# A change to a kernel

A Trainium2 kernel in Tile. Each change is traced through the code before it is run; then its result is given, and at the end why.

## The inputs

From the reference program:

~~~python
kernel_name = 'mk_adj_preln_d4_adj_128_3893f7'
~~~

The reference program's inputs, by name, type and shape:

~~~text
x: float32 [2708, 128]
adj: float32 [2708, 2708]
L1_gnn_msg_w: float32 [128, 256]
L1_gnn_msg_b: float32 [128]
L1_gnn_upd_w: float32 [128, 256]
L1_gnn_upd_b: float32 [128]
L1_gnn_ln_w: float32 [128]
L1_gnn_ln_b: float32 [128]
L2_gnn_W_msg: float32 [128, 128]
L2_gnn_b_msg: float32 [128]
L2_gnn_W_ih: float32 [384, 128]
L2_gnn_W_hh: float32 [384, 128]
L2_gnn_b_ih: float32 [384]
L2_gnn_b_hh: float32 [384]
L3_gnn_ff0_w: float32 [2, 128, 128]
L3_gnn_ff1_w: float32 [2, 128, 128]
L3_gnn_attn_w: float32 [2, 256]
L3_gnn_g1: float32 [128]
L3_gnn_b1: float32 [128]
L3_gnn_g2: float32 [128]
L3_gnn_b2: float32 [128]
~~~

## The kernel

This version passes the check below. Parts that the changes do not touch are left out, as marked.

~~~python
from contextlib import ExitStack
import concourse.bass as bass
import concourse.tile as tile
from concourse import mybir
from concourse._compat import with_exitstack
from concourse.masks import make_identity
F32 = mybir.dt.float32
BF16 = mybir.dt.bfloat16
AF = mybir.ActivationFunctionType
ALU = mybir.AluOpType
AX = mybir.AxisListType
U16 = mybir.dt.uint16
# ... lines 13 to 16 left out
N = 2708
D = 128
NT = (N + P - 1) // P
# ... lines 20 to 31 left out
GROUPS = [(t, min(4, NT - t)) for t in range(0, NT, 4)]
# ... lines 33 to 38 left out
def listed_layers(ctx: ExitStack, tc: tile.TileContext, x, adj, w, out, flag):
# ... lines 40 to 99 left out
    def turn(dst, p, rows, k, first=0, copy=None):
        for q in range(k):
            m = size(first + q)
            nc.tensor.transpose(p[:, q * P : q * P + m], rows(q)[0:m, :], ident[0:m, 0:m])
# ... lines 104 to 125 left out
    before = keep.tile([P, P], BF16, name="before")
# ... lines 127 to 155 left out
    def turn_rows(g):
        t, k = GROUPS[g]
        c, n = span(t, k)
        turn(hT[:, c : c + n], bank("p_h1"), lambda q: h[:, t + q, :], k, t, nc.scalar.copy)
    def blocks_of(g):
        return 4 * g, min(4, NB - 4 * g)
    def destinations(g):
# ... lines 163 to 176 left out
    def split_destinations(g):
# ... lines 178 to 218 left out
    sump = l0.enter_context(tc.tile_pool(name="l0p", bufs=4, space=PSUM))
# ... lines 220 to 222 left out
    LAST = len(GROUPS) - 1
# ... lines 224 to 227 left out
    def load_cut(c, s):
        g0, gk = GROUPS[s]
        lo, hi = window(c)
        if c < LAST:
# ... lines 232 to 243 left out
    def mask_near(c, s):
# ... lines 245 to 247 left out
        for n in range(g0, g0 + gk):
            m = size(n)
            for b in near_blocks(n):
# ... lines 251 to 254 left out
                p = lastp if c == LAST else marked
                v = nears[n, b] = p.tile([P, JB], F32, name=f"near{n}_{b}" if c == LAST else "near")
# ... lines 257 to 261 left out
    def list_cut(c, s, n):
        m = size(n)
        lo = window(c)[0]
        units = []
        for b in range(4 * c, min(4 * c + 4, NB)):
            if b in near_blocks(n):
                units.append((b, nears.pop((n, b))[0:m, 0 : width(b)]))
            elif n < LATER:
                units.insert(0, (b, cuts[c, s][0:m, n - GROUPS[s][0], b * JB - lo : b * JB - lo + width(b)]))
        for k in range(0, len(units), 2):
            for b, v in units[k : k + 2]:
                nc.vector.max(val[0:m, n, b, :], v)
            for b, v in units[k : k + 2]:
                nc.vector.max_index(col[0:m, n, b, :], val[0:m, n, b, :], v)
# ... lines 276 to 287 left out
                sump.tile([P, CH], F32, name="sums")[:, 0 : 2 * (D + 1)].rearrange("p (q d) -> p q d", q=2)
# ... lines 289 to 297 left out
                )
        todo = list(range(g0, g0 + gk))
        js = list(range(t0, t0 + tk))
        turns = [js[q : q + 2] for q in range(0, tk, 2)] if gk < 4 == tk else [[j] for j in js]
        for js in turns:
            p = turnp.tile([P, CH], F32, name="p_T")
            k, n = size(js[0]), len(js)
            for i, j in enumerate(js):
                for q in range(gk):
                    m, e = size(g0 + q), j * P - lo
                    nc.tensor.transpose(
                        p[0:k, i * iw + q * P : i * iw + q * P + m], a[0:m, q, e : e + k], ident[0:m, 0:m]
                    )
            aT = turned.tile([P, CH], F32, name="aT")
            nc.scalar.copy(aT[0:k, 0 : n * iw], p[0:k, 0 : n * iw])
            write_one()
            written.append((
                adjT[0:k, js[0] : js[0] + n, i0 : i0 + iw], aT[0:k, 0 : n * iw].rearrange("p (j i) -> p j i", j=n)
            ))
            if c > 0 and todo and gk == 4:
                products(todo.pop(0))
        for n in todo:
            products(n)
        if c == s:
            for q in range(gk):
                m = size(g0 + q)
                e = (g0 + q) * P - lo
                dg = marked.tile([P, P], F32, name="dg", bufs=2)
                nc.gpsimd.tensor_tensor(dg[0:m, 0:m], a[0:m, q, e : e + m], ident[0:m, 0:m], ALU.mult)
                nc.scalar.activation(
                    dg[0:m, 0:m], dg[0:m, 0:m], AF.Copy, accum_out=own[0:m, g0 + q : g0 + q + 1]
                )
    def invert(g):
        t, k = GROUPS[g]
        r = inv[:, t : t + k]
        for b in range(0, k, 2):
            sums = last_sums if g == LAST else accs[g][b // 2]
            nc.vector.reciprocal(r[:, b : b + 2], sums[:, :, D])
        nc.vector.tensor_scalar(lim[:, 0:k], r, FMAX, None, ALU.min)
        nc.vector.scalar_tensor_tensor(r, r, FMAX, lim[:, 0:k], op0=ALU.is_le, op1=ALU.mult)
    def sums_of(g, q):
        return (last_sums if g == LAST else accs[g][q // 2])[:, q % 2, 0:D]
    def spread(g):
        t, k = GROUPS[g]
        part_x = pool.tile([P, 4, D], F32, bufs=1, name="part_x")
        for q in range(k):
            nc.scalar.activation(part_x[:, q, :], sums_of(g, q), AF.Identity, scale=inv[:, t + q : t + q + 1])
        nc.gpsimd.tensor_tensor(xs[:, t : t + k, :], xs[:, t : t + k, :], part_x[:, 0:k, :], ALU.add)
    def enter(g):
        t, k = GROUPS[g]
        invert(g)
        for q in range(k):
            m = size(t + q)
            nc.vector.scalar_tensor_tensor(
                xs[0:m, t + q, :], sums_of(g, q)[0:m, :], inv[0:m, t + q : t + q + 1], xs[0:m, t + q, :],
                op0=ALU.mult, op1=ALU.add,
            )
        state["m", g] = moments(tiles_of(xs, t, k), "n1")
    def rows(g):
        t, k = GROUPS[g]
        scale_rows(tiles_of(h, t, k), tiles_of(xs, t, k), *factors(*state.pop(("m", g))), AF.Relu)
    ordered.enter_context(tc.manual_schedule())
    load_cut(0, 0)
    load_rest()
    for s in range(1, RING):
        load_cut(0, s)
    nc.vector.tensor_scalar(offdiag, ident, -1.0, 1.0, ALU.mult, ALU.add)
    nc.gpsimd.memset(last_sums, 1.0)
    nc.gpsimd.memset(h0[:, :, D], 1.0)
    state["m", -1] = moments(tiles_of(xs, 0, 4), "n0")
    for q in range(2):
        nc.gpsimd.memset(wheres[q], 0.0)
    order = [(c, s) for c in range(LAST) for s in range(len(GROUPS))]
    mask_near(0, 0)
    for i, (c, s) in enumerate(order):
        g0, gk = GROUPS[s]
        list_cut(c, s, g0)
        if i == 0:
            scale_rows(
                [h0[:, q, 0:D] for q in range(4)], tiles_of(xs, 0, 4), *factors(*state.pop(("m", -1))), AF.Relu
# ... lines 378 to 384 stand in the diff
        if i > 0 and i - 1 + RING < len(order):
            load_cut(*order[i - 1 + RING])
        if c == LAST - 2:
            load_cut(LAST, s)
        if i == 0:
            sum_rows(*GROUPS[1])
        work_cut(c, s)
        if c == 0:
            for stage, g in (
                ((sum_rows, 2), (sum_squares, 1), (sum_rows, 3), (sum_squares, 2), (normal_rows, 1)),
                ((sum_rows, 4), (sum_squares, 3), (normal_rows, 2)),
                ((sum_rows, 5), (sum_squares, 4), (normal_rows, 3)),
                ((sum_squares, 5), (normal_rows, 4)),
                ((normal_rows, 5),),
# ... lines 399 to 417 stand in the diff
        if (c, s) == (0, 3):
            nc.sync.dma_start(msg_wT, w["msg_wT"])
            nc.sync.dma_start(upd_wT, w["upd_wT"])
            for v, name in ((upd_b, "upd_b"), (ln_w, "ln_w"), (ln_b, "ln_b"), (msg_b, "msg_b")):
                nc.sync.dma_start(v, w[name].partition_broadcast(P))
        if (c, s) == (2, 3):
            W_msgT, W_ihT, W_hhT = load(late, "W_msgT"), load(late, "W_ihT"), load(late, "W_hhT")
            b_msg, b_ih, b_hh = load_columns(late, "b_msg"), load_columns(late, "b_ih"), load_columns(late, "b_hh")
            ff0T, ff0, ff1T = load(late, "ff0T"), load(late, "ff0"), load(late, "ff1T")
            attn = load_columns(late, "attn")
# ... lines 428 to 434 stand in the diff
    for q, k in ((0, P), (1, TAIL)):
        nc.scalar.copy(last_sums[0:k, q, :], accs[LAST][0][0:k, q, :])
    for s in range(len(GROUPS)):
        mask_near(LAST, s)
    l0.close()
    gate_b = late.tile([P, 2], F32, name="gate_b")
    half_b = late.tile([P, 1], F32, name="half_b")
    NX = 2 * D + 4
    w_x = late.tile([P, NX], F32, name="w_x")
    def late_weights():
        nc.vector.tensor_tensor(gate_b, b_ih[:, 0:2], b_hh[:, 0:2], ALU.add)
        nc.vector.tensor_scalar(gate_b, gate_b, 0.5, None, ALU.mult)
        nc.vector.tensor_scalar(half_b, b_hh[:, 2:3], 0.5, None, ALU.mult)
        nc.vector.tensor_copy(w_x[:, 0 : 2 * D], ff0T)
        for k in range(2):
            p = bank("p_w")[:, 0:2]
            nc.tensor.matmul(p, ff0[:, k, :], attn[:, 2 * k : 2 * k + 2], start=True, stop=True)
            nc.vector.tensor_copy(w_x[:, 2 * D + k : 2 * D + k + 1], p[:, 1:2])
            nc.vector.tensor_copy(w_x[:, 2 * D + 2 + k : 2 * D + 3 + k], p[:, 0:1])
    with (
        tc.tile_pool(name="l1i", bufs=2, reuse_waits="tile") as work,
        tc.tile_pool(name="l1w", bufs=1, reuse_waits="tile") as once,
        tc.tile_pool(name="l1s", bufs=4, reuse_waits="tile") as selpool,
        tc.tile_pool(name="l1b", bufs=3, reuse_waits="tile") as three,
        tc.tile_pool(name="l1y", bufs=2, space=PSUM, reuse_waits="tile") as ypool,
        tc.tile_pool(name="l1m", bufs=2, space=PSUM, reuse_waits="tile") as mpool,
        tc.tile_pool(name="l1p", bufs=1, space=PSUM, reuse_waits="tile") as acc,
        tc.tile_pool(name="l1r", bufs=1, space=PSUM, reuse_waits="tile") as rpool,
    ):
        def split(dst, src, rest):
            nc.scalar.copy(dst[0], src)
            nc.vector.tensor_tensor(rest, src, dst[0], ALU.subtract)
            nc.scalar.copy(dst[1], rest)
            nc.gpsimd.tensor_tensor(dst[2], rest, dst[1], ALU.subtract)
        def count_rows(t):
            some = work.tile([P, NB, S], BF16, name="some")
            nc.vector.tensor_scalar(some, val[:, t, :, :], 0.0, None, ALU.is_gt)
            with nc.allow_low_precision("counts up to 8"):
                nc.vector.reduce_sum(rows_n[:, t, :], some, AX.X)
        def compare(dst, numbers, op):
            n = numbers.shape[1]
            nc.vector.tensor_tensor(
                dst.rearrange("p b (x r) -> p b x r", r=R),
                count_h.rearrange("p (x r) -> p x r", r=R).unsqueeze(1).to_broadcast([P, n, P // R, R]),
                numbers.unsqueeze(2).to_broadcast([P, n, P // R, R]),
                op,
            )
        def load_late(t):
            units = late_blocks[(t - 1) * AT_ONCE : t * AT_ONCE] if t > 0 else []
            if not units:
                return
            cols = work.tile([P, WIDE, JB], F32, name="cols_a")
            state["late", t] = []
            for i, (n, b) in enumerate(units):
                m, k = size(n), width(b)
                nc.sync.dma_start(cols[0:m, i, 0:k], adj[n * P : n * P + m, b * JB : b * JB + k])
                state["late", t].append((n, b, cols[0:m, i, 0:k]))
        def list_late(t):
            units = state.pop(("late", t), [])
            for n, b, a in units:
                nc.vector.max(val[0 : size(n), n, b, :], a)
            for n, b, a in units:
                nc.vector.max_index(col[0 : size(n), n, b, :], val[0 : size(n), n, b, :], a)
        WIDE_AT = (len(late_blocks) + AT_ONCE - 1) // AT_ONCE + 1
        pieces = [(b, min(WIDE, NB - 1 - b)) for b in range(0, NB - 1, WIDE)]
        def load_wide():
            cols = state["wide"] = work.tile([P, WIDE, JB], F32, name="cols_a")
            for i, (b, k) in enumerate(pieces):
                nc.sync.dma_start(
                    cols[i * TAIL : (i + 1) * TAIL, 0:k, :],
                    adj[FULL * P : N, b * JB : (b + k) * JB].rearrange("r (b e) -> r b e", e=JB),
                )
        def list_wide():
            cols = state.pop("wide")
            tops = once.tile([P, WIDE, S], F32, name="tops")
            tops_at = once.tile([P, WIDE, S], U16, name="tops_at")
            rows_of = [TAIL * sum(k > q for b, k in pieces) for q in range(WIDE)]
            for q, m in enumerate(rows_of):
                nc.vector.max(tops[0:m, q, :], cols[0:m, q, :])
            for q, m in enumerate(rows_of):
# ... lines 515 to 520 left out
        def rank(t):
# ... lines 522 to 525 left out
        def describe(t):
# ... lines 527 to 531 left out
        def select_rows(t):
# ... lines 533 to 544 left out
                st["line"] = work.tile([P, HP], F32, name="line")
# ... lines 546 to 558 left out
            slot = work.tile([P, NB], F32, name="slot")
# ... lines 560 to 611 left out
        def columns(t):
# ... lines 613 to 707 left out
        def update(g, step):
# ... lines 709 to 723 left out
            rows = tiles_of(u, 0, k)
            if step == 1:
                nc.scalar.activation(u[:, 0:k, :], u[:, 0:k, :], AF.Gelu)
            if step == 2:
                nc.vector.tensor_tensor(u[:, 0:k, :], u[:, 0:k, :], h[:, t : t + k, :], ALU.add)
                ups[g].append(moments(rows, "n1u"))
            if step in (3, 6):
                ups[g].append(factors(*ups[g].pop()))
            if step == 4:
                scale_rows(rows, rows, *ups[g].pop(), AF.Identity)
                for v, op in ((ln_w, ALU.mult), (ln_b, ALU.add)):
                    nc.gpsimd.tensor_tensor(u[:, 0:k, :], u[:, 0:k, :], v.unsqueeze(1).to_broadcast([P, k, D]), op)
            if step == 5:
                nc.vector.tensor_tensor(xs[:, t : t + k, :], xs[:, t : t + k, :], u[:, 0:k, :], ALU.add)
                ups[g].append(moments(tiles_of(xs, t, k), "n2"))
            if step == 7:
                scale_rows(tiles_of(h, t, k), tiles_of(xs, t, k), *ups[g].pop(), AF.Relu)
                ups.pop(g)
        def updates(t):
            for g, (first, k) in enumerate(GROUPS):
                step = t - (first + k + 1)
                if 0 <= step < STEPS:
                    update(g, step)
        GB = (NB + 3) // 4
        def period(t, between=()):
            now, c, b, a = (0 <= t + q < NT for q in range(4))
            last = 0 <= t - 1 < NT
            if c and not between:
                put_values(t + 1)
            for k in range(GB):
                for step in between[k : k + 1]:
                    step()
                if now:
                    combine(t, k)
                if k == 0 and c:
                    pass_on(t + 1)
                if k == 1 and a:
                    rank(t + 3)
                if k == 1 and last:
                    gather(t - 1, GB - 2)
                elif k in (3, 5) and now:
                    gather(t, k - 3)
                if now:
                    activate(t, k)
                if k == 1 and last:
                    gather(t - 1, GB - 1)
                    close_tile(t - 1)
                elif k in (3, 5) and now:
                    gather(t, k - 2)
                if k == 1:
                    if now and t % 2 == 0 and t + 2 < NT:
                        project(t // 2 + 1)
                    for g, (first, n) in enumerate(GROUPS):
                        if t == first + n + 1:
                            mix(g)
                if k in (1, 2) and b:
                    fetch(t + 2, k - 1)
                if k == 1 and a:
                    describe(t + 3)
                if k == 2:
                    if now and t % 2 == 0 and t + 2 < NT:
                        sources(t // 2 + 1)
                    if a:
                        select_rows(t + 3)
                    if now and t + 4 < NT:
                        count_rows(t + 4)
                    updates(t)
                if k > 0 and c:
                    put_more(t + 1, k)
                if k == 3 and c:
                    columns(t + 1)
                if k == 3 and b:
                    place(t + 2)
                if k == 4 and a:
                    finish_rows(t + 3)
                if k == 4:
                    load_late(t + 1)
                    if t + 1 == WIDE_AT:
                        load_wide()
                if k == GB - 1:
                    list_late(t)
                    if t == WIDE_AT:
                        list_wide()
        def fetch_both(t):
            for half in range(2):
                fetch(t, half)
# ... lines 810 to 817 stand in the diff
                nc.vector.reduce_sum(rows_n[:, 1:4, :], some4, AX.X)
        def close_lists(_):
# ... lines 820 to 832 stand in the diff
        putpool = puts.enter_context(tc.tile_pool(name="l1q", bufs=2, reuse_waits="tile"))
        for step, n in ((put_values, 0), (put_rest, 0), (finish_rows, 2)):
            step(n)
        if True:
            period(0)
            for t in range(1, NT + 1):
                period(t)
            for t in range(NT + 1, NT + 1 + STEPS):
                updates(t)
        ordered.close()
        puts.close()
        over = fix.tile([P, 2], F32, name="over1")
        many = once.tile([P, NT, NB], BF16, tag="picked", name="many")
        nc.vector.tensor_tensor(many, ends, rows_n, ALU.add)
        nc.vector.tensor_scalar(many, many, float(E), None, ALU.is_gt)
        nc.vector.reduce_sum(over[:, 0:1], many, AX.XY)
        nc.vector.tensor_scalar(many, val[:, :, :, S - 1], 0.0, None, ALU.is_gt)
        nc.vector.reduce_sum(over[:, 1:2], many, AX.XY)
        nc.vector.tensor_tensor(flag, over[:, 0:1], over[:, 1:2], ALU.add)
    lists.close()
    l3 = ctx.enter_context(tc.tile_pool(name="l3", bufs=1))
    h3 = l3.tile([P, NT, D], F32, name="h3")
    mask = l3.tile([P, NT, N], U8, name="mask")
    hv = l3.tile([P, NT, 2, D + 1], F32, name="hv")
    lift = l3.tile([P, NT, 2], F32, name="lift")
    row = l3.tile([P, 2, N], F32, name="row")
    score = l3.tile([P, NT, 4], F32, name="score")
    nc.gpsimd.memset(score[:, NT - 1, :], 0.0)
    nc.gpsimd.memset(hv[:, NT - 1, :, :], 0.0)
    nc.gpsimd.memset(lift[:, NT - 1, :], 0.0)
    nc.gpsimd.memset(mask[:, NT - 1, :], 0)
    ident_8 = l3.tile([P, P], U8, name="ident_8")
    nc.vector.tensor_copy(ident_8, ident)
    PIECE = 5
    below = l3.tile([P, 3 * len(GROUPS) * ((NT + PIECE - 1) // PIECE)], F32, name="below")
    nc.gpsimd.memset(below, 0.0)
    looked = []
    RUNS = ((0, 3), (3, 8), (11, 8), (19, 3))
    MOST = 8
    accs = ctx.enter_context(tc.tile_pool(name="l23p", bufs=1, space=PSUM))
    clock = [0.0]
    following = []
    def follow(steps):
        following.append([steps, clock[0]])
    def spend(units):
        clock[0] += units
    def advance():
        for f in list(following):
            while f[1] <= clock[0]:
                wait = next(f[0], None)
                if wait is None:
                    following.remove(f)
                    break
                f[1] = clock[0] + wait
    ready = set()
    padded = []
    def weigh(run, unit, pool):
        c, n = span(*run)
        j, k = divmod(unit, 2)
        wt = pool.tile([P, n], F32, name="wt") if n == run[1] * P else padded[unit % len(padded)]
        nc.vector.scalar_tensor_tensor(
            wt[:, 0:n], row[:, k, c : c + n], lift[:, j, k : k + 1], mask[:, j, c : c + n],
            op0=ALU.max, op1=ALU.mult,
        )
        return wt
    def products(run, numbers, pool, ahead, before=None):
        banks = None
        wts = []
        units = 2 * NT
        touched = set()
        for u in range(units + ahead):
            if u < units:
                while u // 2 not in ready:
                    spend(0.5)
                    advance()
                wts.append(weigh(run, u, pool))
            v = u - ahead
            if v < 0:
                continue
            if v == 0:
# ... lines 913 to 935 left out
        sums = [banks[s // 3][:, s % 3, :] for s in range(2 * rn)]
# ... lines 937 to 945 left out
    def evacuate(run, banks):
# ... lines 947 to 953 left out
        while s < 2 * rn:
# ... lines 955 to 958 left out
            elif s + k - 1 in tails:
# ... lines 960 to 965 left out
    def close(run, sums, first):
# ... lines 967 to 980 left out
        rows = tiles_of(att, 0, n)
        mv = moments(rows, "n4")
        yield 4.5
        scale_rows(rows, rows, *factors(*mv), AF.Identity)
# ... lines 985 to 1019 left out
    def close_run(run, sums, apart=9):
# ... lines 1021 to 1200 left out
def dense_layers(ctx: ExitStack, tc: tile.TileContext, x, adj, w, out):
# ... lines 1202 to 1243 left out
    def layer_norm(dst, src, groups, relu=False, gain=None, shift=None):
        with tc.tile_pool(name="ln", bufs=1) as pool:
# ... lines 1246 to 1264 left out
            elif gain is None:
# ... lines 1266 to 1270 left out
    def rows_to_T(dst, rows):
        for t0 in range(0, NT, 4):
            p = bank("p_rT")
            ts_ = range(t0, min(t0 + 4, NT))
            for k, t in enumerate(ts_):
                nc.tensor.transpose(p[:, k * P : k * P + size(t)], rows[0 : size(t), t, :], ident[0 : size(t), 0 : size(t)])
# ... lines 1277 to 1289 left out
    layer_norm(h, xs, NT, relu=True)
# ... lines 1291 to 1323 left out
    layer_norm(h, xs, NT, relu=True)
    with tc.tile_pool(name="l1", bufs=1) as keep:
# ... lines 1326 to 1337 left out
        with (
            tc.tile_pool(name="l1a", bufs=1) as apool,
            tc.tile_pool(name="l1s", bufs=2) as spool,
            tc.tile_pool(name="l1r", bufs=3) as rpool,
            tc.tile_pool(name="l1g", bufs=3) as gpool,
            tc.tile_pool(name="l1p", bufs=2, space=PSUM) as bpool,
        ):
            for t in range(NT):
# ... lines 1346 to 1353 left out
                for r0 in range(0, m, 4):
                    rows = rpool.tile([P, N], BF16, name="rows")
                    for q in range(4):
                        nc.sync.dma_start(rows[32 * q : 32 * q + 3, :], parts[r0 + q : r0 + q + 1, :, :])
                    for q in range(4):
# ... lines 1359 to 1361 left out
                        for s in range(2):
                            b = bpool.tile([P, 3 * CH], F32, name="b")
                            for c in range(0, HALF, CH):
                                n = min(CH, HALF - c)
                                nc.tensor.matmul(
                                    b[:, c : c + n],
                                    ones[32 * q : 32 * q + 3, :],
                                    rows[32 * q : 32 * q + 3, s * HALF + c : s * HALF + c + n],
# ... lines 1370 to 1388 left out
        layer_norm(u, u, NT, gain=ln_w, shift=ln_b)
        nc.vector.tensor_tensor(xs, xs, u, ALU.add)
    layer_norm(h, xs, NT, relu=True)
# ... lines 1392 to 1449 left out
    layer_norm(h, xs, NT, relu=True)
# ... lines 1451 to 1611 left out
~~~

## The check

Each version is built for the chip and then run in the instruction-level simulator with its race detector on. The run must end, and the outputs must be finite and agree with the reference within bounds. A version can fail by a data race, a semaphore race, a deadlock, NaN or inf, wrong values, a read of memory that it has not written, or a refusal by the build. The simulator fills memory that was never written with NaN and refuses most reads of bytes that still belong to an earlier tile. Tile gives a tile its slot at its first write; tiles of one tag take their slots in the order in which the code first writes them, while other ready work may be reordered; a deadlock over slots is found when the kernel is built.

## Change 1, to the kernel above

~~~diff
--- before.py
+++ after.py
@@ -378,7 +378,8 @@
             )
         for n in range(g0 + 1, g0 + gk):
             list_cut(c, s, n)
-        if c > 0 and s == 0:
+        off = 1 if c < LAST - 1 else 0
+        if c > 0 and s == off:
             invert(c - 1)
         if i + 1 < len(order):
             mask_near(*order[i + 1])
@@ -399,19 +400,19 @@
                 (),
             )[s]:
                 stage(h0, *GROUPS[g]) if stage is normal_rows else stage(*GROUPS[g])
-        elif s == 1:
+        elif s == 1 + off:
             spread(c - 1)
-        elif s == 2:
+        elif s == 2 + off:
             sum_rows(*GROUPS[c - 1])
-        elif s == 3:
+        elif s == 3 + off:
             sum_squares(*GROUPS[c - 1])
-        elif s == 4:
+        elif s == 4 + off:
             normal_rows(h, *GROUPS[c - 1])
-        elif s == 5:
-            turn_rows(c - 1)
         if c > 1 and s == 0:
+            turn_rows(c - 2)
+        if c > 1 and s == 1:
             destinations(c - 2)
-        if c > 1 and s == 2:
+        if c > 1 and s == 3:
             split_destinations(c - 2)
         if c == LAST - 1 and s > 0:
             work_cut(LAST, s - 1)
@@ -428,7 +429,12 @@
             gain1, shift1, gain2, shift2 = (load_columns(late, v) for v in ("g1", "b1", "g2", "b2"))
             nc.gpsimd.tensor_copy(src_self[:, 0, :], msg_wT[:, 0, :])
             nc.gpsimd.tensor_tensor(src_self[:, 1, :], msg_wT[:, 0, :], msg_wT[:, 1, :], ALU.add)
+    def list_last(n):
+        list_cut(LAST, n // 4, n)
+    for n in range(4):
+        list_last(n)
     enter(LAST - 1)
+    turn_rows(LAST - 2)
     destinations(LAST - 2)
     work_cut(LAST, LAST)
     write_one()
@@ -810,8 +816,6 @@
         def put_rest(t):
             for k in range(1, GB):
                 put_more(t, k)
-        def list_last(n):
-            list_cut(LAST, n // 4, n)
         def count_next(_):
             nc.vector.tensor_scalar(some4, val[:, 1:4, :, :], 0.0, None, ALU.is_gt)
             with nc.allow_low_precision("counts up to 8"):
@@ -820,13 +824,13 @@
             ending.close()
         puts = ExitStack()
         for step, n in (
-            (list_last, 0), (count_rows, 0), (rank, 0), (list_last, 1), (select_rows, 0), (describe, 0), (rows, 4),
-            (list_last, 2), (list_last, 3), (count_next, 0), (turn_rows, 4), (split_destinations, 3),
+            (count_rows, 0), (rank, 0), (list_last, 4), (select_rows, 0), (describe, 0), (rows, 4),
+            (list_last, 5), (list_last, 6), (count_next, 0), (turn_rows, 4), (split_destinations, 3),
             (finish_rows, 0), (fetch_both, 0), (rank, 1), (destinations, 4), (enter, 5), (place, 0), (pass_on, 0),
             (sources, 0), (select_rows, 1), (split_destinations, 4), (rows, 5), (describe, 1),
-            *((list_last, n) for n in range(4, 10)), (columns, 0), (turn_rows, 5), (destinations, 5),
+            *((list_last, n) for n in range(7, 12)), (columns, 0), (turn_rows, 5), (destinations, 5),
             (finish_rows, 1), (fetch_both, 1), (rank, 2), (split_destinations, 5), (place, 1), (select_rows, 2),
-            *((list_last, n) for n in range(10, 16)), (describe, 2), *((list_last, n) for n in range(16, NT)),
+            *((list_last, n) for n in range(12, 17)), (describe, 2), *((list_last, n) for n in range(17, NT)),
             (close_lists, 0),
         ):
             step(n)
~~~

### Trace

1. Hunks in order.
 - (a) `off = 1 if c < LAST - 1 else 0`: `invert(c - 1)` moves from s 0 to s `off`. It touches `inv`, `lim` and the PSUM tiles `accs[c-1]`.
 - (b) `spread`, `sum_rows`, `sum_squares` and `normal_rows` move to s 1..4 plus `off`. They touch `part_x`, `xs`, `h` and `accs`.
 - (c) `turn_rows(c - 1)` at s 5 is removed and `turn_rows(c - 2)` at s 0 is added. `destinations` moves to s 1 and `split_destinations` to s 3. `turn_rows` touches `hT` and bank `p_h1`, and `destinations` reads `hT`.
 - (d) After the main loop, `list_last` is defined and run for n 0..3, and `turn_rows(LAST - 2)` is added. It touches `val`, `col`, `cuts[LAST, 0]` and `hT`.
 - (e) The later definition of `list_last` is removed.
 - (f) The step list is renumbered.

2. Constants. N = 2708 gives NT = 22. GROUPS is (0,4), (4,4), (8,4), (12,4), (16,4), (20,2), so LAST = 5. `order` runs c = 0..4 with s = 0..5. `off` is 1 for c = 1, 2, 3 and 0 for c = 4.

3. Does each stage still run once per group?
 - c = 1: invert(0) at s 1, spread(0) at s 2, sums at s 3, squares at s 4, normal at s 5. The largest index is 4 + 1 = 5, which exists.
 - c = 3: the same pattern for group 2, with `normal_rows` at s 5.
 - c = 4: invert(3) at s 0, spread(3) at s 1, then s 2, 3 and 4.
 The `elif` chain hangs from `if c == 0`, so c = 0 never takes these branches. Groups 0 to 3 are each done once. Group 4 is done by `enter(LAST - 1)` and group 5 by `(enter, 5)`.

4. Can `sump`, with bufs=4 and tag `sums`, run out of slots? `invert` reads `accs[g][b // 2]` for b = 0 and 2, so a full group holds two tiles. The group's own sum runs over all s of its cut.
 - At (1,0), `accs[1]` takes slots 3 and 4 while `accs[0]` keeps 1 and 2. Reading `accs[0]` at s 1 and s 2 needs no further slot.
 - At (2,0), `accs[2]` needs the slots of `accs[0]`. Their last reader is spread(0) at (1,2), written earlier.
 - At (3,0), `accs[3]` needs those of `accs[1]`, last read at (2,2).
 - At (4,0), `accs[4]` needs those of `accs[2]`, last read at (3,2).
 None of these waits points forward in the code.

5. The tight place is the last cut, because `work_cut(LAST, s - 1)` starts at (4,1). Group 5 has two tiles of rows, so it has one `sums` tile, and that must take the slot of `accs[3][0]`. If `off` were 1 there, spread(3) would stand at (4,2), after the allocation, and the scheduled order would deadlock. With `off` = 0, spread(3) runs in the `elif s == 1 + off` branch of that same iteration, above `if c == LAST - 1 and s > 0`. The reads of `accs[3]` therefore precede the write that wants its slot. `off = 1 if c < LAST - 1 else 0` closes this.

6. Is `inv` ready for each delayed reader? `spread(g)` uses `inv[:, t + q : t + q + 1]` as its scale. In every c, invert comes one s earlier. The write is on VectorE and the read on ScalarE, an edge that Tile tracks with a semaphore. `enter(4)` calls `invert(4)` itself.

7. Do the statistics stages of neighbouring groups overlap? At c = 0, `(normal_rows, 5)` is the last, at s 4. Group 0 starts `sum_rows` at (1,3). Group 2 ends at (3,5), and group 3 starts `sum_rows` at (4,2). The pipelines of groups 0 to 3, at c = 1 to 4, do not interleave. `part_x` has bufs=1, and its GpSimd reader is written before the next `spread`. The bodies of the sum stages are left out.

8. `turn_rows` coverage. The `c > 1 and s == 0` branch gives groups 0, 1 and 2 at c = 2, 3 and 4. Group 3 comes after `enter(LAST - 1)`, and groups 4 and 5 in the step list. The source for group 2 is `normal_rows(h, ...)` at (3,5), one iteration before (4,0). For group 3 it is at (4,4), before the end of the loop. All six slices of `hT` are filled.

9. Does a reader of `hT` now come before its writer? `destinations(0)` is at (2,1) after turn at (2,0); `destinations(2)` is at (4,1) after (4,0); `destinations(3)` stands directly below `turn_rows(LAST - 2)`. Splits 0..2 run at s 3, each after its destinations, and split 3 remains in the step list. `msg_wT` is fetched at (0,3), well ahead. The destination bodies are left out; no printed line reads these `hT` groups in between.

10. `p_h1` comes from `bank`, whose pool is left out. The tile is written by the transposes and read by `nc.scalar.copy`, both inside `turn`, so it is never held over another helper. `enter(4)` reads `accs[4]` only. The moved call leaves no bank open across another allocation.

11. Early listing of n = 0..3. `list_cut(5, 0, n)` visits b from 20 up to NB. In `units`, the first branch pops `nears[n, b]`, filled for the last cut only by `mask_near(LAST, s)`, which stands below. Could a block of 20 or more be near tile 0..3? The near blocks feed the diagonal masking with `offdiag`. Rows 0..511 have their diagonal in columns 0..511, far below block 20 of 21 to 24 blocks (`GB` covers steps 3 and 5). The definition of `near_blocks` is left out, but a diagonal reading gives no KeyError. The branch taken is `elif n < LATER`, reading `cuts[5, 0]`.

12. Who writes `cuts[5, 0]`, and is it still live? `load_cut(LAST, s)` runs at c = LAST - 2 = 3, before this point. The old code read the same entry after `l0.close()` and after every `work_cut(LAST, ...)`, so the entry and its storage outlast the new, earlier read. `list_cut` writes only `val` and `col` for those n and blocks, and the other cuts wrote different block indices. The `max` and `max_index` pair keeps its order and operands, and Tile puts the wait on the VectorE read-after-write.

13. The definition of `list_last` now stands in the enclosing function before its first use, and the step list reaches the same name. Coverage: 0..3, then 4, 5, 6, `range(7, 12)`, `range(12, 17)` and `range(17, 22)`. That is 22 tiles, each once, so no `nears.pop` repeats and none is missed. The near tiles for high n are filled by `mask_near(LAST, s)` before the steps begin.

14. Consumers. `count_rows(0)` reads `val` row 0, complete from (d). `count_next` reads 1..3, also complete. `period(0)` calls `rank(3)` and `count_rows(4)`; tile 4 is listed by then. `close_lists` still comes after tile 21.

15. Weighing. Every stage keeps its producer ahead, and the slot order is consistent. The riskiest new access is the delayed read of `accs[c-1]` by `spread` against the four `sump` slots, closed by `off` being 0 at c = LAST - 1. Second is the early `list_last` with `nears`, which rests on the unseen `near_blocks`. The forecast is a pass.

Verdict before the run: it passes the check (chance of passing: 90 in 100).

### Result

The version passed the check. It also gave the right result on a Trainium2 chip.

## Why change 1 passed

A near version deadlocked:

~~~text
DeadlockException: Deadlock detected!
Tile sums_2571 (needed by I-2580, InstMatmult from kernel.py::295) is waiting for a slot of tag 'sums' (without tag= or offset=, a tile's tag is its name) of pool 'l0p' (bufs=4); all of that tag's slots are held by sums_1892, sums_1893, sums_2423, sums_2424.
If the tiles on a line above must be live at the same time, raise bufs= for their tag or give some of them another tag.
  line 1600, in kernel: with tile.TileContext(nc) as tc:
~~~

From that version to this one:

~~~diff
--- before.py
+++ after.py
@@ -379,5 +379,6 @@
         for n in range(g0 + 1, g0 + gk):
             list_cut(c, s, n)
-        if c > 0 and s == 1:
+        off = 1 if c < LAST - 1 else 0
+        if c > 0 and s == off:
             invert(c - 1)
         if i + 1 < len(order):
@@ -400,15 +401,14 @@
             )[s]:
                 stage(h0, *GROUPS[g]) if stage is normal_rows else stage(*GROUPS[g])
-        elif s == 0:
-            if c > 1:
-                turn_rows(c - 2)
-        elif s == 2:
+        elif s == 1 + off:
             spread(c - 1)
-        elif s == 3:
+        elif s == 2 + off:
             sum_rows(*GROUPS[c - 1])
-        elif s == 4:
+        elif s == 3 + off:
             sum_squares(*GROUPS[c - 1])
-        elif s == 5:
+        elif s == 4 + off:
             normal_rows(h, *GROUPS[c - 1])
+        if c > 1 and s == 0:
+            turn_rows(c - 2)
         if c > 1 and s == 1:
             destinations(c - 2)
~~~

`l0p` holds four `sums` tiles. `invert` steps over a full group in pairs, so each such group keeps two, and two groups fill the pool. In the last pass, c = 4, `accs[3]` and `accs[4]` are both alive, and `work_cut(LAST, s - 1)` begins at s = 1 and needs one more tile for `accs[5]`. A slot frees only after `spread(3)`, the last reader of `accs[3]`.

The near version ran `invert` at `s == 1` and `spread` at `s == 2` for every c, so the new tile came at (4,1) and its slot's last reader at (4,2). Its message shows this: `sums_2571`, needed by matmul I-2580, waits while `sums_1892`, `sums_1893`, `sums_2423` and `sums_2424` hold all four slots. These are likely the pairs of `accs[3]` and `accs[4]`; the message does not name the groups.

Here `off = 1 if c < LAST - 1 else 0` gives 0 at c = 4. `invert(3)` runs at (4,0), and `spread(3)` at (4,1) is written above `if c == LAST - 1 and s > 0`. For c = 1 to 3 the delay is harmless: after `spread(c - 1)` at s = 2, the next pair is needed only at (c + 1, 0). The rule, a slot's last reader must be issued before the tile that needs it where `tc.manual_schedule()` fixes the order and the reader would otherwise stand behind work that waits for that tile, comes from the message and the code's order.

The trace in hindsight. Step 5 decided it: it placed `spread(3)` at (4,1) before the allocation for `accs[5]` and foresaw that an `off` of 1 there would deadlock, which the near version's message confirms. Step 11 rested on the left-out `near_blocks` and on an estimate of 21 to 24 blocks; steps 7, 9 and 10 rested partly on left-out bodies or pools. The pass settles that listing tiles 0 to 3 early raised no missing `nears` entry, and that the moved `turn_rows` and `destinations` gave right values, on the chip as well.

To carry over. When the last reader of a rotating PSUM tile is delayed in a software pipeline with a fixed schedule, count the live tiles in the final pass too, where an extra group's work starts early, and check that the reader is still written before the allocation that needs its slot.
